# A change to a kernel

A Trainium2 kernel in Tile for eight cores. Each change is traced through the code before it is run; then its result is given, and at the end why.

## The inputs

From the reference program:

~~~python
kernel_name = 'mk_seq_preln_d1_jaxref_r8_f9361c'
~~~

The reference program's inputs, by name, type and shape, before any split over the cores:

~~~text
L0_attn_hidden_states: bfloat16 [4, 512, 512]
L0_attn_q_weight: bfloat16 [512, 512]
L0_attn_q_scale: bfloat16 [512]
L0_attn_k_weight: bfloat16 [128, 512]
L0_attn_k_scale: bfloat16 [128]
L0_attn_v_weight: bfloat16 [128, 512]
L0_attn_v_scale: bfloat16 [128]
L0_attn_o_weight: bfloat16 [512, 512]
L0_attn_o_scale: bfloat16 [512]
L0_ffn_w1: bfloat16 [1792, 512]
L0_ffn_mean_w1: bfloat16 [1792, 512]
L0_ffn_w2: bfloat16 [512, 1792]
L0_ffn_mean_w2: bfloat16 [512, 1792]
L0_ffn_w3: bfloat16 [1792, 512]
L0_ffn_mean_w3: bfloat16 [1792, 512]
~~~

## The kernel

This version passes the check below.

~~~python
from contextlib import ExitStack
import concourse.bass as bass
from concourse import masks, mybir
AX = ("core_a", "core_b", "hbm")
G8 = [list(range(8))]
F32 = mybir.dt.float32
BF = mybir.dt.bfloat16
F16 = mybir.dt.float16
ALU = mybir.AluOpType
ACT = mybir.ActivationFunctionType
X = mybir.AxisListType.X
HID = 512
INTER = 1792
SHI = INTER // 8
MSC = 256.0
TB = 2.0**50
def input_shard_spec():
    return {
        "L0_attn_hidden_states": (("core_a", "core_b"), None, None),
        "L0_attn_o_weight": (AX, None),
        "L0_attn_o_scale": (AX,),
        "L0_ffn_w1": (AX, None),
        "L0_ffn_mean_w1": (AX, None),
        "L0_ffn_w3": (AX, None),
        "L0_ffn_mean_w3": (AX, None),
        "L0_ffn_w2": (AX, None),
        "L0_ffn_mean_w2": (AX, None),
    }
def kernel(tc, ins, outs):
    nc = tc.nc
    out = outs[0]
    A = {k.replace("L0_attn_", "").replace("L0_ffn_", "f_"): v for k, v in ins.items()}
    ENG = mybir.EngineType
    with ExitStack() as es:
        const = es.enter_context(tc.sbuf_pool(name="const", bufs=1))
        wk2 = es.enter_context(tc.sbuf_pool(name="wk2", bufs=2))
        wkp = es.enter_context(tc.sbuf_pool(name="wkp", bufs=10))
        psx = es.enter_context(tc.psum_pool(name="psx", bufs=2))
        psm = es.enter_context(tc.psum_pool(name="psm", bufs=3))
        pss = es.enter_context(tc.psum_pool(name="pss", bufs=1))
        es.enter_context(tc.manual_schedule(engines={ENG.PE, ENG.Activation, ENG.DVE, ENG.Pool, ENG.SP}))
        x = A["hidden_states"]
        x_all = const.tile([128, 4, HID], BF, name="x_all")
        wn = const.tile([128, 6, HID], BF, name="wn")
        xv = x[0].rearrange("(t p) f -> p t f", p=128)
        qv = A["q_weight"][:, :].rearrange("(t p) f -> p t f", p=128)
        scb = const.tile([128, 8], BF, name="scb")
        nc.sync.dma_start(out=x_all[:, 0:2, :], in_=xv[:, 0:2, :])
        nc.scalar.dma_start(out=wn[:, 4, :], in_=A["k_weight"][:, :])
        nc.sync.dma_start(out=x_all[:, 2:4, :], in_=xv[:, 2:4, :])
        nc.sync.dma_start(out=wn[:, 0:2, :], in_=qv[:, 0:2, :])
        nc.scalar.dma_start(out=scb[:, 4:5], in_=A["k_scale"][:].rearrange("(p o) -> p o", o=1))
        nc.sync.dma_start(out=scb[:, 0:4], in_=A["q_scale"][:].rearrange("(t p) -> p t", p=128))
        nc.sync.dma_start(out=wn[:, 2:4, :], in_=qv[:, 2:4, :])
        fw = const.tile([112, 2, 2, HID], BF, name="fw")
        fm = const.tile([112, 2, 2, HID], BF, name="fm")
        for w, nm in ((0, "1"), (1, "3")):
            nc.sync.dma_start(out=fw[:, w, :, :], in_=A["f_w" + nm][:, :].rearrange("(c p) f -> p c f", p=112))
            nc.sync.dma_start(out=fm[:, w, :, :], in_=A["f_mean_w" + nm][:, :].rearrange("(c p) f -> p c f", p=112))
        fw2 = const.tile([128, 896], BF, name="fw2")
        fm2 = const.tile([128, 896], BF, name="fm2")
        nc.sync.dma_start(out=fw2[:], in_=A["f_w2"][:, :].rearrange("h (two f) -> (h two) f", two=2))
        nc.sync.dma_start(out=fm2[:], in_=A["f_mean_w2"][:, :].rearrange("h (two f) -> (h two) f", two=2))
        nc.sync.dma_start(out=wn[:, 5, :], in_=A["v_weight"][:, :])
        nc.sync.dma_start(out=scb[:, 5:6], in_=A["v_scale"][:].rearrange("(p o) -> p o", o=1))
        wo = const.tile([64, HID], BF, name="wo")
        nc.sync.dma_start(out=wo[:], in_=A["o_weight"][:, :])
        nc.sync.dma_start(out=scb[:64, 6:7], in_=A["o_scale"][:].rearrange("(p o) -> p o", o=1))
        wz = const.tile([128, 512], BF, name="wz")
        nc.vector.memset(wz[:].bitcast(F32), 0.0)
        half = const.tile([128, 1], F32, name="half")
        nc.vector.memset(half[:], -0.5)
        selq = const.tile([128, 2, 4, 4, 32], F16, name="selq")
        nc.vector.memset(selq[:].rearrange("p t r j s -> p (t r j s)").bitcast(F32), 0.0)
        selk = const.tile([128, 8, 32], F16, name="selk")
        nc.vector.memset(selk[:].rearrange("p g s -> p (g s)").bitcast(F32), 0.0)
        mpads = []
        for i in range(4):
            mp = const.tile([128, 4, 128], BF, name=f"mpad{i}")
            nc.vector.memset(mp[:].rearrange("p r s -> p (r s)").bitcast(F32), 0.0)
            mpads.append(mp)
        pid = nc.vector.partition_id()
        dume = const.tile([128, 1], F32, name="dume")
        nc.scalar.activation(out=dume[:], in_=half[:], func=ACT.Exp)
        id16 = const.tile([128, 128], F16, name="id16")
        masks.make_identity(nc, id16[:])
        WqT = const.tile([128, 2, 4, 4, 4, 32], F16, name="WqT")
        WkT = const.tile([128, 4, 8, 32], F16, name="WkT")
        nc.gpsimd.memset(WkT[:].rearrange("p k g s -> p (k g) s")[:, :, 16:32].bitcast(F32), 0.0)
        nc.gpsimd.memset(WqT[:].rearrange("p a k r j s -> p (a k r j) s")[:, :, 16:32].bitcast(F32), 0.0)
        idb = const.tile([128, 128], BF, name="idb")
        nc.vector.tensor_copy(out=idb[:], in_=id16[:])
        kb = const.tile([128, 1], F32, name="kb")
        idr = id16[:].rearrange("p (j s) -> p j s", s=32)
        nc.vector.tensor_reduce(out=kb[:], in_=idr[:, :, 16:17], axis=mybir.AxisListType.XY, op=ALU.add)
        nc.vector.tensor_scalar(out=kb[:], in0=kb[:], scalar1=MSC, scalar2=None, op0=ALU.mult)
        nc.vector.tensor_copy(out=selk[:, :, 0:16], in_=id16[:].rearrange("p (g s) -> p g s", s=16))
        for tp in range(2):
            for jl in range(2):
                nc.vector.tensor_copy(out=selq[:, tp, :, 2 * tp + jl, 0:16],
                                      in_=id16[:, jl * 64:(jl + 1) * 64].rearrange("p (r s) -> p r s", s=16))
        for i in range(6):
            wps = psx.tile([128, 512], F32, name="wps", tag="ex")
            nc.tensor.matmul(wps[:], lhsT=wz[:, 0:128], rhs=wz[:], start=True, stop=True)
        xnT = const.tile([128, 4, 512], F16, name="xnT")
        asum = const.tile([128, 8], F32, name="asum")
        cs = const.tile([128, 8], F32, name="cs")
        ch = const.tile([128, 8], F16, name="ch")
        WvT = const.tile([128, 4, 128], F16, name="WvT")
        def stats(xt, nm):
            st = wk2.tile([128, 6], F32, name="st" + nm)
            nc.vector.bn_stats(out=st[:], in_=xt)
            return st
        def rstd2(sts, nm):
            n = len(sts)
            mv = wk2.tile([128, n, 2], F32, name="mv" + nm)
            for i, st in enumerate(sts):
                nc.vector.bn_aggr(out=mv[:, i, :], in_=st[:])
            ve = wk2.tile([128, n], F32, name="ve" + nm)
            nc.vector.tensor_scalar(out=ve[:], in0=mv[:, :, 1], scalar1=1e-5, scalar2=None, op0=ALU.add)
            rs = wk2.tile([128, n], F32, name="rs" + nm)
            nc.gpsimd.tensor_tensor(out=rs[:], in0=ve[:], in1=half[:].to_broadcast([128, n]), op=ALU.pow)
            return mv, rs
        def wabs(t):
            src, n = (wn[:, t, :], 128) if t < 6 else (wo[:], 64)
            junk = wk2.tile([128, HID], BF, name="junk")
            nc.scalar.activation(out=junk[:n], in_=src, func=ACT.Abs, accum_out=asum[:n, t:t + 1])
        def wscale(lo, hi, n=128):
            nc.vector.scalar_tensor_tensor(out=cs[:n, lo:hi], in0=asum[:n, lo:hi], scalar=HID * 1e-8,
                                           in1=scb[:n, lo:hi], op0=ALU.max, op1=ALU.mult)
        idp = idb[:].rearrange("p (j r s) -> p r j s", j=2, r=4)
        def wtrans(t):
            if t == 4:
                tp = psx.tile([128, 4, 128], BF, name="wtp", tag="ex")
                for k in range(4):
                    nc.tensor.transpose(tp[:, k, :], wn[:, t, k * 128:(k + 1) * 128], idb[:])
                nc.scalar.activation(out=WkT[:].rearrange("p k g s -> p (k g) s")[:, :, 0:16],
                                     in_=tp[:].rearrange("p k (e s) -> p (k e) s", s=16), func=ACT.Sign)
            else:
                tp = psx.tile([128, 4, 4, 2, 16], F32, name="wtq", tag="ex")
                for k in range(4):
                    nc.tensor.matmul(tp[:, k], lhsT=wn[:, t, k * 128:(k + 1) * 128], rhs=idp, start=True, stop=True)
                j0 = 2 * (t % 2)
                nc.scalar.activation(out=WqT[:, t // 2].rearrange("p k r j s -> p (k r) j s")[:, :, j0:j0 + 2, 0:16],
                                     in_=tp[:].rearrange("p k r j s -> p (k r) j s"), func=ACT.Sign)
        sgs, Ds = {}, {}
        def wsg(t, dt):
            n = 128 if t < 6 else 64
            src = wn[:, t, :] if t < 6 else wo[:]
            wabs(t)
            sg = const.tile([128, HID], dt, name=f"sg{t}")
            nc.scalar.activation(out=sg[:n], in_=src, func=ACT.Sign)
            sgs[t] = sg
        def wD(t, dt):
            n = 128 if t < 6 else 64
            wscale(t, t + 1, n)
            D = const.tile([128, 128], dt, name=f"D{t}")
            idt = idb if dt == BF else id16
            nc.vector.tensor_scalar(out=D[:n, :n], in0=idt[:n, :n], scalar1=cs[:n, t:t + 1], scalar2=1.0 / HID,
                                    op0=ALU.mult, op1=ALU.mult)
            Ds[t] = D
        def wT(t, dst):
            n = 128 if t < 6 else 64
            tp = psm.tile([128, 4, n], F32, name=f"dtp{t}", tag="mx")
            for k in range(4):
                nc.tensor.matmul(tp[:, k, :], lhsT=sgs[t][:n, k * 128:(k + 1) * 128], rhs=Ds[t][:n, :n], start=True,
                                 stop=True)
            nc.scalar.copy(out=dst[:], in_=tp[:])
        cqk = const.tile([128, 2, 4], F32, name="cqk")
        ckp = const.tile([128, 2], F32, name="ckp")
        def kscale():
            wscale(4, 5)
            nc.vector.tensor_scalar(out=ch[:, 4:5], in0=cs[:, 4:5], scalar1=1.0 / HID, scalar2=None, op0=ALU.mult)
            ps = psm.tile([128, 2], F32, name="ckps", tag="mx")
            for a in range(2):
                nc.tensor.matmul(ps[:, a:a + 1], lhsT=selk[:, 4 * a:4 * a + 4, :].rearrange("p g s -> p (g s)"),
                                 rhs=ch[:, 4:5], start=True, stop=True)
            nc.vector.tensor_copy(out=ckp[:], in_=ps[:])
        def qsc_a(a):
            wscale(2 * a, 2 * a + 2)
            nc.vector.tensor_scalar(out=ch[:, 2 * a:2 * a + 2], in0=cs[:, 2 * a:2 * a + 2], scalar1=1.0 / HID, scalar2=None,
                                    op0=ALU.mult)
        def qsc_b(a):
            ps = psm.tile([128, 4], F32, name="cqps", tag="mx")
            for r in range(4):
                for tp in range(2):
                    nc.tensor.matmul(ps[:, r:r + 1], lhsT=selq[:, tp, r].rearrange("p j s -> p (j s)"),
                                     rhs=ch[:, 2 * a + tp:2 * a + tp + 1], start=tp == 0, stop=tp == 1)
            nc.vector.tensor_scalar(out=cqk[:, a, :], in0=ps[:], scalar1=0.25, scalar2=ckp[:, a:a + 1],
                                    op0=ALU.mult, op1=ALU.mult)
        def xnorm(t, mv, rs, i):
            xn = wk2.tile([128, HID], F16, name="xn")
            nc.vector.tensor_scalar(out=xn[:], in0=x_all[:, t, :], scalar1=mv[:, i, 0:1], scalar2=rs[:, i:i + 1],
                                    op0=ALU.subtract, op1=ALU.mult)
            return xn
        def xtrans(t, xn):
            tp = psm.tile([128, 4, 128], F16, name="tp", tag="mx")
            for k in range(4):
                nc.tensor.transpose(tp[:, k, :], xn[:, k * 128:(k + 1) * 128], id16[:])
            return tp
        def xevac(t, tp, act):
            dst = xnT[:, :, t * 128:(t + 1) * 128]
            if act:
                nc.scalar.copy(out=dst, in_=tp[:])
            else:
                nc.vector.tensor_copy(out=dst, in_=tp[:])
        KT = const.tile([128, 2, 512], F16, name="KT")
        KTm = const.tile([128, 2, 4, 512], F16, name="KTm")
        nc.gpsimd.memset(KTm[:].rearrange("p a j k -> p (a j k)").bitcast(F32), 0.0)
        def kmask(a, js):
            for j in js:
                g = slice(32 * j, 32 * j + 32)
                nc.gpsimd.tensor_copy(out=KTm[g, a, j, :], in_=KT[g, a, :])
        kps = {}
        def kproj(a, pool, tag, ks=(0, 1, 2, 3)):
            if ks[0] == 0:
                kpt = pool.tile([128, 512], F32, name="kps", tag=tag)
                kps[a] = kpt
            ps = kps[a]
            for k in ks:
                nc.tensor.matmul(ps[:], lhsT=WkT[:, k, 4 * a:4 * a + 4, :].rearrange("p j s -> p (j s)"),
                                 rhs=xnT[:, k, :], start=k == 0, stop=k == 3)
            if ks[-1] == 3:
                nc.scalar.activation(out=KT[:, a, :], in_=ps[:], func=ACT.Identity, bias=kb[:])
        QT = const.tile([128, 2, 4, 256], F16, name="QT")
        xo = const.tile([128, 4, 256], F16, name="xo")
        def qproj(a, r, pool, tag):
            ps = pool.tile([128, 256], F32, name="qps", tag=tag)
            for k in range(4):
                nc.tensor.matmul(ps[:], lhsT=WqT[:, a, k, r].rearrange("p j s -> p (j s)"), rhs=xo[:, k, :],
                                 start=k == 0, stop=k == 3)
            nc.scalar.activation(out=QT[:, a, r, :], in_=ps[:], func=ACT.Copy, scale=cqk[:, a, r:r + 1])
        V = const.tile([128, 4, 8, 17], BF, name="V")
        vps = {}
        def vproj(pool, tag, ts):
            if ts[0] == 0:
                vpt = pool.tile([128, 4, 128], F32, name="vps", tag=tag)
                vps[0] = vpt
            ps = vps[0]
            for t in ts:
                for k in range(4):
                    nc.tensor.matmul(ps[:, t, :], lhsT=xnT[:, k, t * 128:(t + 1) * 128], rhs=WvT[:, k, :],
                                     start=k == 0, stop=k == 3)
            if ts[-1] == 3:
                nc.scalar.copy(out=V[:, :, :, 0:16], in_=ps[:].rearrange("p t (g d) -> p t g d", d=16))
        def warm(n):
            for i in range(n):
                wps = psm.tile([128, 512], F32, name="wps2", tag="mx")
                nc.tensor.matmul(wps[:], lhsT=wz[:, 0:128], rhs=wz[:], start=True, stop=True)
        wabs(4)
        wtrans(4)
        warm(2)
        s0 = stats(x_all[:, 0, :], "a")
        s1 = stats(x_all[:, 1, :], "b")
        mv0, rs0 = rstd2([s0, s1], "a")
        s2 = stats(x_all[:, 2, :], "a")
        s3 = stats(x_all[:, 3, :], "b")
        mv1, rs1 = rstd2([s2, s3], "a")
        wtrans(0)
        warm(2)
        wabs(0)
        wabs(1)
        xn0 = xnorm(0, mv0, rs0, 0)
        xn1 = xnorm(1, mv0, rs0, 1)
        tp0 = xtrans(0, xn0)
        tp1 = xtrans(1, xn1)
        xevac(0, tp0, True)
        xevac(1, tp1, True)
        wtrans(1)
        kscale()
        xn2 = xnorm(2, mv1, rs1, 0)
        xn3 = xnorm(3, mv1, rs1, 1)
        tp2 = xtrans(2, xn2)
        tp3 = xtrans(3, xn3)
        xevac(2, tp2, False)
        xevac(3, tp3, False)
        wtrans(2)
        wabs(2)
        kproj(0, psm, "mx")
        nc.vector.tensor_copy(out=xo[:], in_=xnT[:, :, bass.ds((pid % 2) * 256, 256)])
        qsc_a(0)
        qsc_b(0)
        qproj(0, 0, psm, "mx")
        qproj(0, 1, psm, "mx")
        W13 = const.tile([128, 8, INTER], BF, name="W13")
        W2 = const.tile([128, 8, 14, 64], BF, name="W2")
        Wo = const.tile([128, 8, 4, 64], BF, name="Wo")
        sW13 = const.tile([128, 8, SHI], BF, name="sW13")
        sW2 = const.tile([128, 14, 64], BF, name="sW2")
        sWo = const.tile([128, 4, 64], BF, name="sWo")
        every = const.tile([128, 8, 4], F32, name="every")
        d = const.tile([112, 2, 2, HID], BF, name="d")
        d2 = const.tile([128, 896], BF, name="d2")
        co = const.tile([128, 4], F32, name="co")
        sd = const.tile([112, 2, 2, HID], BF, name="sd")
        sd2 = const.tile([128, 896], BF, name="sd2")
        cI = const.tile([128, 3, 128], BF, name="cI")
        flat = lambda ap: ap.rearrange("p c f -> p (c f)")
        ones = const.tile([128, 128], F32, name="ones")
        nc.gpsimd.memset(ones[:], 1.0)
        part = const.tile([128, 4], F32, name="part")
        nc.gpsimd.memset(part[:], 0.0)
        nc.gpsimd.memset(V[:, :, :, 16:17], 1.0)
        def fp_d(w):
            a, b, o, t = (fw[:, w], fm[:, w], d[:, w], sd[:, w]) if w < 2 else (fw2[:], fm2[:], d2[:], sd2[:])
            nc.gpsimd.tensor_tensor(out=o, in0=a, in1=b, op=ALU.subtract)
            nc.gpsimd.tensor_scalar(out=t, in0=o, scalar1=TB, scalar2=TB, op0=ALU.mult, op1=ALU.mult)
        fp_d(0)
        kmask(0, (2, 3, 0, 1))
        fp_d(1)
        fp_d(2)
        pidg = nc.gpsimd.partition_id()
        x_own = const.tile([128, 2, HID], BF, name="x_own")
        def xown():
            nc.gpsimd.tensor_copy(out=x_own[:], in_=x_all[:, bass.ds((pidg % 2) * 2, 2), :])
        def fp_sgn(w):
            t = flat(sd[:, w]) if w < 2 else sd2[:]
            nc.vector.tensor_scalar(out=t, in0=t, scalar1=1.0, scalar2=-1.0, op0=ALU.min, op1=ALU.max)
        def fp_sum():
            ps = psm.tile([128, 3, 128], F32, name="dps", tag="mx")
            for w in range(3):
                dd, ss, n, m = (flat(d[:, w]), flat(sd[:, w]), 112, 8) if w < 2 else (d2[:], sd2[:], 128, 7)
                for c in range(m):
                    nc.tensor.matmul(ps[:, w, :], lhsT=dd[:, c * 128:(c + 1) * 128], rhs=ss[:, c * 128:(c + 1) * 128],
                                     start=c == 0, stop=c == m - 1)
            dg = const.tile([128, 3, 128], F32, name="dg")
            nc.vector.tensor_tensor(out=dg[:], in0=ps[:], in1=id16[:].rearrange("p (o c) -> p o c", o=1).to_broadcast([128, 3, 128]),
                                    op=ALU.mult)
            nc.vector.tensor_reduce(out=part[:, 0:3], in_=dg[:], axis=X, op=ALU.add)
        def fp_x():
            with tc.collective(replica_groups=G8, shared_outs=[every[:]], sems=1) as cc:
                (s0,) = cc.sems
                inc = cc.remote_dma_broadcast_einops(every[:], part[:], remote_sem=s0, repeat="R p f -> S p R f")
                cc.wait_inc(s0, inc, acquire=[every[:]])
        def fp_coef():
            tot = const.tile([128, 4], F32, name="tot")
            nc.vector.tensor_reduce(out=tot[:], in_=every[:].rearrange("p r f -> p f r"), axis=X, op=ALU.add)
            cps = psm.tile([128, 4], F32, name="cps", tag="mx")
            nc.tensor.matmul(cps[:], lhsT=ones[:], rhs=tot[:], start=True, stop=True)
            nc.vector.tensor_scalar(out=co[:], in0=cps[:], scalar1=1.0 / (HID * INTER), scalar2=None, op0=ALU.mult)
            for w in range(3):
                nc.vector.tensor_scalar(out=cI[:, w, :], in0=idb[:], scalar1=co[:, w:w + 1], scalar2=None, op0=ALU.mult)
        def fp_w(w, b):
            tp = psm.tile([128, 2, SHI], F32, name="ftp", tag="mx")
            for kl in range(2):
                k = 2 * b + kl
                for c in range(2):
                    o = tp[:, kl, c * 112:(c + 1) * 112]
                    nc.tensor.matmul(o, lhsT=fm[:, w, c, k * 128:(k + 1) * 128], rhs=idb[:112, :112], start=True, stop=False)
                    nc.tensor.matmul(o, lhsT=sd[:, w, c, k * 128:(k + 1) * 128], rhs=cI[:112, w, :112], start=False, stop=True)
            nc.scalar.copy(out=sW13[:, w * 4 + 2 * b:w * 4 + 2 * b + 2, :], in_=tp[:])
        def fp_w2(lo, hi):
            tp = psm.tile([128, hi - lo, 128], F32, name="ftp2", tag="mx")
            for c in range(lo, hi):
                nc.tensor.matmul(tp[:, c - lo, :], lhsT=fm2[:, c * 128:(c + 1) * 128], rhs=idb[:], start=True, stop=False)
                nc.tensor.matmul(tp[:, c - lo, :], lhsT=sd2[:, c * 128:(c + 1) * 128], rhs=cI[:, 2, :], start=False, stop=True)
            nc.scalar.activation(out=sW2[:].rearrange("p (two c) h -> p two c h", two=2)[:, :, lo:hi, :],
                                 in_=tp[:].rearrange("p c (h two) -> p two c h", two=2), func=ACT.Copy, scale=0.5)
        def fp_gather():
            with tc.collective(replica_groups=G8, shared_outs=[W13[:], W2[:], Wo[:]], sems=3) as cc:
                s0, s1, s2 = cc.sems
                i2 = cc.remote_dma_broadcast_einops(Wo[:].rearrange("p r k h -> p r (k h)"),
                                                    sWo[:].rearrange("p k h -> p (k h)"), remote_sem=s2,
                                                    repeat="R p f -> S p R f")
                i0 = cc.remote_dma_broadcast_einops(W13[:], sW13[:], remote_sem=s0, repeat="R p k i -> S p k (R i)")
                i1 = cc.remote_dma_broadcast_einops(W2[:].rearrange("p r t h -> p r (t h)"),
                                                    sW2[:].rearrange("p t h -> p (t h)"), remote_sem=s1,
                                                    repeat="R p f -> S p R f")
                cc.wait_inc(s2, i2, acquire=[Wo[:]])
                cc.wait_inc(s0, i0, acquire=[W13[:]])
                cc.wait_inc(s1, i1, acquire=[W2[:]])
        Q2 = {}
        units = [(0, 0), (0, 1), (1, 0), (1, 1)]
        MX = 5
        MROW = 3
        def M(step):
            qt, a = units[step // 8]
            i = step % 4
            r = (step % 8) // 4 * 2 + i // 2
            jp = 1 - i % 2
            mp = mpads[qt * 2 + a]
            if step < MX:
                ps2 = psx.tile([128, 2, 512], F32, name="mps2", tag="ex")
            for jl in range(2):
                j = 2 * jp + jl
                if step < MX:
                    ps = ps2[:, jl, :]
                else:
                    ps1 = psm.tile([128, 512], F32, name="mps", tag="mx")
                    ps = ps1[:]
                if step < MROW or step > 8 and step % 2 == 0:
                    g = slice(32 * j, 32 * j + 16)
                    nc.tensor.matmul(ps, lhsT=QT[g, a, r, qt * 128:(qt + 1) * 128], rhs=KT[g, a, :], start=True, stop=True)
                else:
                    nc.tensor.matmul(ps, lhsT=QT[:, a, r, qt * 128:(qt + 1) * 128], rhs=KTm[:, a, j, :], start=True,
                                     stop=True)
                if step >= MX:
                    nc.vector.tensor_reduce(out=mp[:, r, 32 * j + 16:32 * j + 17], in_=ps, axis=X, op=ALU.max,
                                            negate=True)
            if step < MX:
                mo = mp[:, r, :].rearrange("p (j s) -> p j s", s=32)[:, 2 * jp:2 * jp + 2, 16]
                nc.vector.tensor_reduce(out=mo, in_=ps2[:], axis=X, op=ALU.max, negate=True)
        def T(hu):
            qt, a = units[hu // 2]
            rh = hu % 2
            mp = mpads[qt * 2 + a]
            mst = psx.tile([128, 2, 128], BF, name="mst", tag="ex")
            for rl in range(2):
                nc.tensor.transpose(mst[:, rl, :], mp[:, 2 * rh + rl, :], idb[:])
            q2 = wk2.tile([128, 2, 128], F16, name="q2")
            nc.vector.scalar_tensor_tensor(out=q2[:], in0=mst[:], scalar=1.0 / MSC,
                                           in1=QT[:, a, 2 * rh:2 * rh + 2, qt * 128:(qt + 1) * 128], op0=ALU.mult,
                                           op1=ALU.add)
            Q2[hu] = q2
        attn, PT, PVt = {}, {}, {}
        def E(e):
            hu = e // 4
            a = units[hu // 2][1]
            ktp, jp = e % 4 // 2, e % 2
            q2 = Q2[hu]
            ps = psx.tile([128, 2, 2, 256], F32, name="sps", tag="ex")
            for ktl in range(2):
                for jl in range(2):
                    j, kt = 2 * jp + jl, 2 * ktp + ktl
                    nc.tensor.matmul(ps[:, jl, ktl, :], lhsT=KTm[:, a, j, kt * 128:(kt + 1) * 128],
                                     rhs=q2[:], start=True, stop=True)
            p = wkp.tile([128, 2, 2, 2, 128], BF, name="p")
            nc.scalar.activation(out=p[:], in_=ps[:].rearrange("p j k (r q) -> p j k r q", r=2), func=ACT.Exp)
            PT[hu, jp, ktp] = p
        def PV(hu, j):
            a = units[hu // 2][1]
            jp, jl = j // 2, j % 2
            if j == 0:
                pvn = pss.tile([128, 8, 17], F32, name="pv", tag="pv")
                PVt[hu] = pvn
            pv = PVt[hu]
            for rl in range(2):
                for kt in range(4):
                    nc.tensor.matmul(pv[:, j * 2 + rl, :], lhsT=PT[hu, jp, kt // 2][:, jl, kt % 2, rl, :],
                                     rhs=V[:, kt, 4 * a + j, :], start=kt == 0, stop=kt == 3)
        def norm(hu):
            qt, a = units[hu // 2]
            rh = hu % 2
            if qt not in attn:
                atn = wk2.tile([128, HID], BF, name="attn")
                attn[qt] = atn
            at, pv = attn[qt], PVt[hu]
            rec = wk2.tile([128, 8, 1], F32, name="rec")
            nc.vector.reciprocal(out=rec[:], in_=pv[:, :, 16:17])
            ov = at[:, a * 256:a * 256 + 256].rearrange("p (j r d) -> p j r d", r=4, d=16)[:, :, 2 * rh:2 * rh + 2, :]
            nc.vector.tensor_tensor(out=ov, in0=pv[:, :, 0:16].rearrange("p (j r) d -> p j r d", r=2),
                                    in1=rec[:].rearrange("p (j r) o -> p j r o", r=2).to_broadcast([128, 4, 2, 16]),
                                    op=ALU.mult)
        X1, HT, GG, AT, YP = {}, {}, {}, {}, {}
        def tail_a(qt, ks):
            at = attn[qt]
            if ks[0] == 0:
                atn = wk2.tile([128, 4, 128], BF, name="atT")
                AT[qt] = atn
            tp = psm.tile([128, len(ks), 128], BF, name="ttp", tag="mx")
            for i, k in enumerate(ks):
                nc.tensor.transpose(tp[:, i, :], at[:, k * 128:(k + 1) * 128], idb[:])
            nc.scalar.copy(out=AT[qt][:, ks[0]:ks[-1] + 1, :], in_=tp[:])
        def tail_y(qt, ks):
            if ks[0] == 0:
                ypt = psm.tile([128, 8, 64], F32, name="yp", tag="mx")
                YP[qt] = ypt
                nc.tensor.matmul(ypt[:].rearrange("p r h -> p (r h)"), lhsT=idb[:], rhs=x_own[:, qt, :], start=True,
                                 stop=False)
            for k in ks:
                nc.tensor.matmul(YP[qt][:], lhsT=AT[qt][:, k, :], rhs=Wo[:, :, k, :], start=False, stop=k == 3)
        def tail_b(qt):
            yp = YP[qt][:].rearrange("p r h -> p (r h)")
            mv, rs = rstd2([stats(yp, "c")], "c")
            x1 = wk2.tile([128, HID], F32, name="x1")
            nc.scalar.copy(out=x1[:], in_=yp)
            X1[qt] = x1
            return mv, rs
        def tail_c(qt, mv, rs):
            h = wk2.tile([128, HID], BF, name="h")
            nc.vector.tensor_scalar(out=h[:], in0=X1[qt][:], scalar1=mv[:, 0, 0:1], scalar2=rs[:, 0:1],
                                    op0=ALU.subtract, op1=ALU.mult)
            tp = psm.tile([128, 4, 128], BF, name="ttp", tag="mx")
            for k in range(4):
                nc.tensor.transpose(tp[:, k, :], h[:, k * 128:(k + 1) * 128], idb[:])
            hT = wk2.tile([128, 4, 128], BF, name="hT")
            nc.scalar.copy(out=hT[:], in_=tp[:])
            HT[qt] = hT
            G = wk2.tile([128, 14, 128], BF, name="G")
            GG[qt] = G
        def ffn(qt, m):
            hT, G = HT[qt], GG[qt]
            ps = psm.tile([128, 2, 2, 128], F32, name="gu", tag="mx")
            for w in range(2):
                for ml in range(2):
                    it = 2 * m + ml
                    for k in range(4):
                        nc.tensor.matmul(ps[:, w, ml, :], lhsT=W13[:, w * 4 + k, it * 128:(it + 1) * 128],
                                         rhs=hT[:, k, :], start=k == 0, stop=k == 3)
            th = wk2.tile([128, 2, 128], BF, name="th")
            nc.scalar.activation(out=th[:], in_=ps[:, 0], func=ACT.Tanh, scale=0.5)
            sg = wk2.tile([128, 2, 128], F32, name="sgt")
            nc.vector.scalar_tensor_tensor(out=sg[:], in0=th[:], scalar=1.0, in1=ps[:, 0], op0=ALU.add, op1=ALU.mult)
            nc.vector.tensor_tensor(out=G[:, 2 * m:2 * m + 2, :], in0=sg[:], in1=ps[:, 1], op=ALU.mult)
        FO = {}
        def fin_mm(its):
            if its[0] == 0:
                fon = psm.tile([128, 8, 64], F32, name="fo", tag="mx")
                FO[0] = fon
            for it in its:
                nc.tensor.matmul(FO[0][:], lhsT=GG[0][:, it, :], rhs=W2[:, :, it, :], start=it == 0, stop=it == 13)
        of = out[:, :, :].rearrange("b (hf qt q) f -> qt q (b hf) f", hf=2, qt=2)
        def send(qt, o, c0, n):
            oal = const.tile([128, 8, n], BF, name=f"oall{qt}_{c0}")
            with tc.collective(replica_groups=G8, shared_outs=[oal[:]], sems=1) as cc:
                (s0,) = cc.sems
                inc = cc.remote_dma_broadcast_einops(oal[:], o[:], remote_sem=s0, repeat="R p f -> S p R f")
                cc.wait_inc(s0, inc, acquire=[oal[:]])
            nc.sync.dma_start(out=of[qt, :, :, c0:c0 + n], in_=oal[:])
        def fin_out():
            o = const.tile([128, HID], BF, name="o0")
            nc.vector.tensor_tensor(out=o[:], in0=FO[0][:].rearrange("p r h -> p (r h)"), in1=X1[0][:], op=ALU.add)
            send(0, o, 0, HID)
        def fin_parts(parts):
            c0 = 0
            for n in parts:
                fo = psm.tile([128, n // 64, 64], F32, name="foh", tag="mx")
                for it in range(14):
                    nc.tensor.matmul(fo[:], lhsT=GG[1][:, it, :], rhs=W2[:, c0 // 64:(c0 + n) // 64, it, :], start=it == 0,
                                     stop=it == 13)
                o = const.tile([128, n], BF, name=f"oh{c0}")
                nc.vector.tensor_tensor(out=o[:], in0=fo[:].rearrange("p r h -> p (r h)"),
                                        in1=X1[1][:, c0:c0 + n], op=ALU.add)
                send(1, o, c0, n)
                c0 += n
        rest, mr = {}, {}
        LAG = 6
        F = {}
        def at_step(st, *fs):
            F.setdefault(st, []).extend(fs)
        def stash(dct, key, fn):
            dct[key] = fn()
        at_step(0, lambda: qproj(0, 2, psm, "mx"), lambda: wtrans(3), lambda: wabs(3))
        at_step(1, lambda: qproj(0, 3, psm, "mx"), lambda: qsc_a(1), lambda: kproj(1, psm, "mx", (0, 1)), lambda: fp_sgn(0))
        at_step(2, lambda: kproj(1, psm, "mx", (2, 3)), lambda: qsc_b(1), lambda: fp_sgn(1), lambda: kmask(1, range(4)), xown)
        at_step(3, lambda: qproj(1, 0, psm, "mx"))
        at_step(4, lambda: qproj(1, 1, psm, "mx"), lambda: wsg(5, F16), lambda: fp_sgn(2))
        at_step(5, fp_sum, fp_x)
        at_step(6, lambda: wD(5, F16), lambda: wT(5, WvT))
        at_step(7, lambda: vproj(psm, "mx", (0, 1)))
        at_step(8, lambda: vproj(psm, "mx", (2, 3)))
        at_step(9, lambda: qproj(1, 2, psm, "mx"))
        at_step(10, lambda: qproj(1, 3, psm, "mx"))
        at_step(11, fp_coef, lambda: wsg(6, BF))
        at_step(12, lambda: fp_w(0, 0), lambda: wD(6, BF))
        at_step(13, lambda: fp_w(0, 1))
        at_step(14, lambda: fp_w(1, 0))
        at_step(15, lambda: fp_w(1, 1))
        at_step(16, lambda: wT(6, sWo))
        at_step(17, lambda: fp_w2(0, 4))
        at_step(18, lambda: fp_w2(4, 7), fp_gather)
        for hu in range(8):
            o = 4 * hu + LAG
            at_step(o + 4, lambda hu=hu: PV(hu, 0), lambda hu=hu: PV(hu, 1))
            at_step(o + 5, lambda hu=hu: PV(hu, 2), lambda hu=hu: PV(hu, 3))
            at_step(o + 6, lambda hu=hu: norm(hu))
        at_step(25, lambda: tail_a(0, (0, 1, 2, 3)))
        at_step(26, lambda: tail_y(0, (0, 1)))
        at_step(27, lambda: tail_y(0, (2, 3)), lambda: stash(mr, 0, lambda: tail_b(0)))
        at_step(29, lambda: tail_c(0, *mr[0]))
        at_step(32, lambda: ffn(0, 0), lambda: ffn(0, 1))
        at_step(34, lambda: ffn(0, 2))
        at_step(35, lambda: ffn(0, 3))
        at_step(37, lambda: ffn(0, 4))
        at_step(38, lambda: tail_a(1, (0, 1)), lambda: tail_y(1, (0, 1)))
        at_step(39, lambda: ffn(0, 5), lambda: ffn(0, 6))
        at_step(42, lambda: fin_mm(range(0, 2)), lambda: tail_a(1, (2, 3)), lambda: fin_mm(range(2, 4)),
                lambda: tail_y(1, (2, 3)),
                lambda: stash(mr, 1, lambda: tail_b(1)),
                lambda: fin_mm(range(4, 14)), lambda: tail_c(1, *mr[1]), lambda: fin_out())
        for m in range(7):
            at_step(46, lambda m=m: ffn(1, m))
        at_step(47, lambda: fin_parts((256, 256)))
        for st in range(48):
            if st < 32:
                M(st)
            if 0 <= st - LAG < 32:
                E(st - LAG)
            if st % 4 == 0 and 4 <= st <= 32:
                T(st // 4 - 1)
            for f in F.get(st, []):
                f()
~~~

## The check

Each version is built for the chip and then run in the instruction-level simulator with its race detector on. The run must end, and the outputs must be finite and agree with the reference within bounds. A version can fail by a data race, a semaphore race, a deadlock, NaN or inf, wrong values, a read of memory that it has not written, or a refusal by the build. The simulator fills memory that was never written with NaN and refuses most reads of bytes that still belong to an earlier tile. Tile gives a tile its slot at its first write; tiles of one tag take their slots in the order in which the code first writes them, while other ready work may be reordered; a deadlock over slots is found when the kernel is built.

## Change 1, to the kernel above

~~~diff
--- before.py
+++ after.py
@@ -34,9 +34,9 @@
     with ExitStack() as es:
         const = es.enter_context(tc.sbuf_pool(name="const", bufs=1))
         wk2 = es.enter_context(tc.sbuf_pool(name="wk2", bufs=2))
-        wkp = es.enter_context(tc.sbuf_pool(name="wkp", bufs=10))
-        psx = es.enter_context(tc.psum_pool(name="psx", bufs=2))
-        psm = es.enter_context(tc.psum_pool(name="psm", bufs=3))
+        wkp = es.enter_context(tc.sbuf_pool(name="wkp", bufs=20))
+        psx = es.enter_context(tc.psum_pool(name="psx", bufs=3))
+        psm = es.enter_context(tc.psum_pool(name="psm", bufs=4))
         pss = es.enter_context(tc.psum_pool(name="pss", bufs=1))
         es.enter_context(tc.manual_schedule(engines={ENG.PE, ENG.Activation, ENG.DVE, ENG.Pool, ENG.SP}))
         x = A["hidden_states"]
@@ -205,12 +205,10 @@
             else:
                 nc.vector.tensor_copy(out=dst, in_=tp[:])
         KT = const.tile([128, 2, 512], F16, name="KT")
-        KTm = const.tile([128, 2, 4, 512], F16, name="KTm")
-        nc.gpsimd.memset(KTm[:].rearrange("p a j k -> p (a j k)").bitcast(F32), 0.0)
-        def kmask(a, js):
-            for j in js:
-                g = slice(32 * j, 32 * j + 32)
-                nc.gpsimd.tensor_copy(out=KTm[g, a, j, :], in_=KT[g, a, :])
+        KP = const.tile([128, 2, 2, 256], F16, name="KP")
+        def kpair(a):
+            nc.gpsimd.tensor_tensor(out=KP[:, a, 0, :], in0=KT[:, a, 0:256], in1=KT[:, a, 256:512], op=ALU.add)
+            nc.gpsimd.tensor_tensor(out=KP[:, a, 1, :], in0=KT[:, a, 0:256], in1=KT[:, a, 256:512], op=ALU.subtract)
         kps = {}
         def kproj(a, pool, tag, ks=(0, 1, 2, 3)):
             if ks[0] == 0:
@@ -306,7 +304,6 @@
             nc.gpsimd.tensor_tensor(out=o, in0=a, in1=b, op=ALU.subtract)
             nc.gpsimd.tensor_scalar(out=t, in0=o, scalar1=TB, scalar2=TB, op0=ALU.mult, op1=ALU.mult)
         fp_d(0)
-        kmask(0, (2, 3, 0, 1))
         fp_d(1)
         fp_d(2)
         pidg = nc.gpsimd.partition_id()
@@ -369,46 +366,58 @@
                 cc.wait_inc(s2, i2, acquire=[Wo[:]])
                 cc.wait_inc(s0, i0, acquire=[W13[:]])
                 cc.wait_inc(s1, i1, acquire=[W2[:]])
+        shr = pss.tile([128, 512], F32, name="shr")
         Q2 = {}
         units = [(0, 0), (0, 1), (1, 0), (1, 1)]
-        MX = 5
-        MROW = 3
+        AS = 100
+        FIX = {}
+        def assisted(step):
+            return step >= AS and step % 4 == 0
         def M(step):
             qt, a = units[step // 8]
             i = step % 4
             r = (step % 8) // 4 * 2 + i // 2
             jp = 1 - i % 2
             mp = mpads[qt * 2 + a]
-            if step < MX:
-                ps2 = psx.tile([128, 2, 512], F32, name="mps2", tag="ex")
+            pus, abv = [], []
             for jl in range(2):
                 j = 2 * jp + jl
-                if step < MX:
-                    ps = ps2[:, jl, :]
-                else:
-                    ps1 = psm.tile([128, 512], F32, name="mps", tag="mx")
-                    ps = ps1[:]
-                if step < MROW or step > 8 and step % 2 == 0:
-                    g = slice(32 * j, 32 * j + 16)
-                    nc.tensor.matmul(ps, lhsT=QT[g, a, r, qt * 128:(qt + 1) * 128], rhs=KT[g, a, :], start=True, stop=True)
-                else:
-                    nc.tensor.matmul(ps, lhsT=QT[:, a, r, qt * 128:(qt + 1) * 128], rhs=KTm[:, a, j, :], start=True,
-                                     stop=True)
-                if step >= MX:
-                    nc.vector.tensor_reduce(out=mp[:, r, 32 * j + 16:32 * j + 17], in_=ps, axis=X, op=ALU.max,
-                                            negate=True)
-            if step < MX:
-                mo = mp[:, r, :].rearrange("p (j s) -> p j s", s=32)[:, 2 * jp:2 * jp + 2, 16]
-                nc.vector.tensor_reduce(out=mo, in_=ps2[:], axis=X, op=ALU.max, negate=True)
+                g = slice(32 * j, 32 * j + 16)
+                pu = psm.tile([128, 2, 256], F32, name="mps", tag="mx")
+                rhs = KP[g, a].rearrange("p w k -> p (w k)") if assisted(step) else KT[g, a, :]
+                nc.tensor.matmul(pu[:].rearrange("p w k -> p (w k)"), lhsT=QT[g, a, r, qt * 128:(qt + 1) * 128],
+                                 rhs=rhs, start=True, stop=True)
+                pus.append(pu)
+                if assisted(step):
+                    ab = wk2.tile([128, 256], F32, name="ab")
+                    nc.scalar.activation(out=ab[:], in_=pu[:, 1, :], func=ACT.Abs)
+                    abv.append(ab)
+            def fix():
+                for jl in range(2):
+                    c = 32 * (2 * jp + jl) + 16
+                    if abv:
+                        jk = wk2.tile([128, 256], BF, name="jk")
+                        nc.vector.tensor_tensor_reduce(out=jk[:], in0=pus[jl][:, 0, :], in1=abv[jl][:], scale=-0.5,
+                                                       scalar=3.0e38, op0=ALU.add, op1=ALU.min,
+                                                       accum_out=mp[:, r, c:c + 1])
+                    else:
+                        nc.vector.tensor_reduce(out=mp[:, r, c:c + 1], in_=pus[jl][:].rearrange("p w k -> p (w k)"),
+                                                axis=X, op=ALU.max, negate=True)
+            if abv:
+                FIX[step + 1] = fix
+            else:
+                fix()
+            if step in FIX:
+                FIX.pop(step)()
         def T(hu):
             qt, a = units[hu // 2]
             rh = hu % 2
             mp = mpads[qt * 2 + a]
-            mst = psx.tile([128, 2, 128], BF, name="mst", tag="ex")
+            mst = shr[:, 256:384].bitcast(BF).rearrange("p (r q) -> p r q", r=2)
             for rl in range(2):
                 nc.tensor.transpose(mst[:, rl, :], mp[:, 2 * rh + rl, :], idb[:])
             q2 = wk2.tile([128, 2, 128], F16, name="q2")
-            nc.vector.scalar_tensor_tensor(out=q2[:], in0=mst[:], scalar=1.0 / MSC,
+            nc.vector.scalar_tensor_tensor(out=q2[:], in0=mst, scalar=1.0 / MSC,
                                            in1=QT[:, a, 2 * rh:2 * rh + 2, qt * 128:(qt + 1) * 128], op0=ALU.mult,
                                            op1=ALU.add)
             Q2[hu] = q2
@@ -418,25 +427,23 @@
             a = units[hu // 2][1]
             ktp, jp = e % 4 // 2, e % 2
             q2 = Q2[hu]
-            ps = psx.tile([128, 2, 2, 256], F32, name="sps", tag="ex")
+            ps = [psx.tile([128, 2, 256], F32, name="sps", tag="ex") for _ in range(2)]
             for ktl in range(2):
                 for jl in range(2):
                     j, kt = 2 * jp + jl, 2 * ktp + ktl
-                    nc.tensor.matmul(ps[:, jl, ktl, :], lhsT=KTm[:, a, j, kt * 128:(kt + 1) * 128],
-                                     rhs=q2[:], start=True, stop=True)
-            p = wkp.tile([128, 2, 2, 2, 128], BF, name="p")
-            nc.scalar.activation(out=p[:], in_=ps[:].rearrange("p j k (r q) -> p j k r q", r=2), func=ACT.Exp)
-            PT[hu, jp, ktp] = p
+                    g = slice(32 * j, 32 * j + 17)
+                    nc.tensor.matmul(ps[jl][:, ktl, :], lhsT=KT[g, a, kt * 128:(kt + 1) * 128],
+                                     rhs=q2[g].rearrange("p r q -> p (r q)"), start=True, stop=True)
+            for jl in range(2):
+                p = wkp.tile([128, 2, 2, 128], BF, name="p")
+                nc.scalar.activation(out=p[:].rearrange("p k r q -> p k (r q)"), in_=ps[jl][:], func=ACT.Exp)
+                PT[hu, 2 * jp + jl, ktp] = p
         def PV(hu, j):
             a = units[hu // 2][1]
-            jp, jl = j // 2, j % 2
-            if j == 0:
-                pvn = pss.tile([128, 8, 17], F32, name="pv", tag="pv")
-                PVt[hu] = pvn
-            pv = PVt[hu]
+            pv = PVt[hu] = shr[:, 0:136].rearrange("p (m d) -> p m d", d=17)
             for rl in range(2):
                 for kt in range(4):
-                    nc.tensor.matmul(pv[:, j * 2 + rl, :], lhsT=PT[hu, jp, kt // 2][:, jl, kt % 2, rl, :],
+                    nc.tensor.matmul(pv[:, j * 2 + rl, :], lhsT=PT[hu, j, kt // 2][:, kt % 2, rl, :],
                                      rhs=V[:, kt, 4 * a + j, :], start=kt == 0, stop=kt == 3)
         def norm(hu):
             qt, a = units[hu // 2]
@@ -542,7 +549,7 @@
             dct[key] = fn()
         at_step(0, lambda: qproj(0, 2, psm, "mx"), lambda: wtrans(3), lambda: wabs(3))
         at_step(1, lambda: qproj(0, 3, psm, "mx"), lambda: qsc_a(1), lambda: kproj(1, psm, "mx", (0, 1)), lambda: fp_sgn(0))
-        at_step(2, lambda: kproj(1, psm, "mx", (2, 3)), lambda: qsc_b(1), lambda: fp_sgn(1), lambda: kmask(1, range(4)), xown)
+        at_step(2, lambda: kproj(1, psm, "mx", (2, 3)), lambda: qsc_b(1), lambda: fp_sgn(1), lambda: kpair(0), lambda: kpair(1), xown)
         at_step(3, lambda: qproj(1, 0, psm, "mx"))
         at_step(4, lambda: qproj(1, 1, psm, "mx"), lambda: wsg(5, F16), lambda: fp_sgn(2))
         at_step(5, fp_sum, fp_x)
~~~

### Trace

1. Hunks in order.
   - Pools: `wkp` 10 to 20, `psx` 2 to 3, `psm` 3 to 4; `pss` stays 1.
   - `KTm`, its memset and `kmask` go. `KP` [128,2,2,256] F16 and `kpair` come, on Pool.
   - The call `kmask(0, ...)` between `fp_d(0)` and `fp_d(1)` goes.
   - A single `shr` tile in `pss` replaces the `pv` tiles and `mst`.
   - `M` uses row slices of `QT` and `KT` only, into one `mx` tile per j. It gains an assisted branch with `AS = 100`.
   - `E` uses 17-row slices of `KT` and `q2`, two one-bank `ex` tiles and two `p` tiles.
   - `PV` reads `PT[hu, j, kt // 2]` and writes `shr[:, 0:136]`.
   - Step 2 calls `kpair(0)` and `kpair(1)` in place of `kmask(1, ...)`.

2. PSUM space. The old `ex` slot was two banks, set by `mps2` and the old `sps` (1024 fp32). What remains under `ex` is `wps` (512 fp32), `wtp` (1 KiB), `wtq` (4·4·2·16 = 512 fp32) and the new `sps` (512 fp32), so one bank each. The sum is 3 + 4 + 1 = 8 banks, exactly the eight that exist; the largest `mx` tiles (`gu`, `yp`, `vps`, the new `mps`) are 2 KiB. It fits with none left.

3. SBUF. Old `p` was 2048 B × 10, the new one is 1024 B × 20: equal. `KTm` freed 8192 B and `KP` takes 2048 B. `ab` and `jk` are created only when `step >= AS`; M runs for 0 to 31, so they never exist. The total shrinks.

4. Who still needs `KTm`? Its readers were `M` and `E`, both rewritten; no name is left dangling. `KP` is written by Pool and read only under `assisted(step)`, never true. `kpair(1)` reads `KT[:, 1]`, which `kproj(1, ..., (2, 3))` writes earlier in the same step-2 list, and `kpair(0)` follows `kproj(0)`. Operands are all SBUF F16 on the same partitions, legal for GpSimd. Values are small: row 32j+16 gives 512 for the sum and 0 for the difference, so nothing becomes non-finite.

5. Does a 17-row contraction keep the max subtraction? `WkT` has zeros at s = 16..31, so KT rows there hold only the bias `kb`. `kb` is `MSC` where p % 32 == 16, else 0. Thus row 32j+16 is 256 and rows 17 to 31 are 0. `q2` row 32j+16 is mst/256 plus QT's row, which is 0 because `WqT` is zeroed there. The product is 256·(−max/256) = −max. `slice(32 * j, 32 * j + 17)` includes offset 16, so the term is in. Dropped rows contribute zero. M's 16 rows exclude the bias row, as they should; QT is zero there anyway.

6. Shapes in `E`. lhsT is `KT[g, a, kt*128:...]`, [17,128]; rhs is [17,256]; the output `ps[jl][:, ktl, :]` is [128,256]. Both operands start at 32j, one of 0, 32, 64, 96. Exp writes `p` [128, k, (r q)]. `PV` for j, kt reads `PT[hu, j, kt // 2][:, kt % 2, rl, :]`. For e = 3: ktp = 1, jp = 1, keys (0,2,1) and (0,3,1), tiles kt 2 and 3. The index mapping agrees.

7. Row tiles sharing a bank. The Trainium skill's PSUM page says unordered TensorE writes from different row tiles of one tiling mode into one bank and quadrant collide or give wrong sums. In `E` the order is jl 0, 1, 0, 1, with `ps[0]` only from row tile 2jp and `ps[1]` only from 2jp+1. Each is its own one-bank tile. In `M` each j has its own `pu`. A slot passes to another row tile only after its ACT or DVE reader. `warm` tiles have no reader, but they use K = 128 and occupy every row group. `shr` takes only K = 128 writes from T and PV. No pair of different row tiles meets in a bank.

8. Is `shr` safe between PE and DVE? T(hu) runs at 4hu+4, PV(hu) at 4hu+10 and 4hu+11, norm(hu) at 4hu+12. At step 12: T(2) transposes into columns 256:384, DVE forms q2, then norm(0) reads 0:136. Step 14 starts PV(1), which overwrites 0:136 after norm(0) in program order. All are views of one tile, so the write-after-read edge is tracked, and same-bank accesses of two engines within a tensor are serialised. Edges point backward in code order only, so no cycle forms.

9. Could the transposes damage `pv`? The skill's PSUM page says a transpose of 2-byte elements clears the bank's written bits and leaves other data. An open PV accumulation would be hurt. But kt 0..3 are issued back to back inside `PV`, with PE in `manual_schedule`; T is issued at steps divisible by 4, before the F list, while PV sits at remainders 2 and 3. T(2) does clear the bits before norm(0) reads, yet a read takes data, and within `pv` later `start=True` groups already clear the bits of earlier ones. Nothing accumulates there afterwards.

10. Alignment of `mst`: 128 fp32 columns bitcast to 256 BF, split 2 × 128, each run 256 B and even. The transposed pairs land on aligned words. The output dtype matches `mp`'s BF. `norm` reads m = 0..7, and j*2+rl covers 0 to 7 over the four PV calls, so no unwritten bytes are read.

11. Slots in `psm`. M takes two tiles before its reductions. Long-lived tiles beside it: `kps` over steps 1–2, `vps` over 7–8, `yp` over 26–27; that is three of four. At step 42 `yp`, `fo` and `ttp` are live together: three again. A strictly cyclic assignment would have blocked the three-slot original here, so slots come from whatever is free. No shortage appears.

12. Slots in `psx` and `wkp`. E needs two of three `ex` slots, both released by its Exps; the next E takes the third and then one released slot. The `p` tiles: E(e) finds its slots once those of E(e−10) and before are released. For e = 10 that is step 16, while PV(0, 0) and PV(0, 1) ran at step 10. At the tightest, e = 4hu+10 runs at step 4hu+16, against PV at 4hu+11. It holds.

13. M's data. Step 0 needs `QT[:,0,0]` and KT a = 0, emitted before the loop. Step 4 needs r = 2, from the step-0 list; step 8 needs a = 1, r = 0, from step 3; step 12 needs r = 2, from step 9; step 31 needs r = 3, from step 10. `abv` is empty, so `fix()` runs at once and all 512 columns are reduced with `negate=True` into `mp`. T(0) at step 4 sees steps 0 to 3 complete. `FIX` stays empty.

14. Weighing. No certain fault was found. The riskiest new access is `shr` carrying both `mst` and `pv` in one bank; it is closed by both being views of the one `shr` tile and by the unbroken `for kt in range(4)` group. Remaining doubt is over the builder's handling of the bitcast PSUM view. The forecast is that the version should pass.

Verdict before the run: it passes the check (chance of passing: 83 in 100).

### Result

The version passed the check.

## Why change 1 passed

A near version deadlocked:

~~~text
concourse.bass_interp.DeadlockException: Deadlock detected!
Tile mst_696 (needed by I-697, InstMatmult from kernel.py::417) is waiting for a slot of tag 'pv' of pool 'pss' (bufs=1); all of that tag's slots are held by pv_619.
If the tiles on a line above must be live at the same time, raise bufs= for their tag or give some of them another tag.
Core 0, ins I-698, InstMatmult from kernel.py::417 deadlocked waiting for instruction I-697, InstMatmult from kernel.py::417 to start in instruction I-698
Core 0, ins I-700, InstTensorScalarPtr from kernel.py::419 deadlocked waiting for instruction I-698, InstMatmult from kernel.py::417 to complete in instruction I-700
[cut]
~~~

From that version to this one:

~~~diff
--- before.py
+++ after.py
@@ -367,4 +367,5 @@
                 cc.wait_inc(s0, i0, acquire=[W13[:]])
                 cc.wait_inc(s1, i1, acquire=[W2[:]])
+        shr = pss.tile([128, 512], F32, name="shr")
         Q2 = {}
         units = [(0, 0), (0, 1), (1, 0), (1, 1)]
@@ -413,9 +414,9 @@
             rh = hu % 2
             mp = mpads[qt * 2 + a]
-            mst = pss.tile([128, 2, 128], BF, name="mst", tag="pv")
+            mst = shr[:, 256:384].bitcast(BF).rearrange("p (r q) -> p r q", r=2)
             for rl in range(2):
                 nc.tensor.transpose(mst[:, rl, :], mp[:, 2 * rh + rl, :], idb[:])
             q2 = wk2.tile([128, 2, 128], F16, name="q2")
-            nc.vector.scalar_tensor_tensor(out=q2[:], in0=mst[:], scalar=1.0 / MSC,
+            nc.vector.scalar_tensor_tensor(out=q2[:], in0=mst, scalar=1.0 / MSC,
                                            in1=QT[:, a, 2 * rh:2 * rh + 2, qt * 128:(qt + 1) * 128], op0=ALU.mult,
                                            op1=ALU.add)
@@ -440,8 +441,5 @@
         def PV(hu, j):
             a = units[hu // 2][1]
-            if j == 0:
-                pvn = pss.tile([128, 8, 17], F32, name="pv", tag="pv")
-                PVt[hu] = pvn
-            pv = PVt[hu]
+            pv = PVt[hu] = shr[:, 0:136].rearrange("p (m d) -> p m d", d=17)
             for rl in range(2):
                 for kt in range(4):
~~~

The easiest place to break is step 12. T(2) runs there before the F list, so its transposes precede `norm(0)`, the last reader of the `pv` data that PV(0, 0) to PV(0, 3) wrote at steps 10 and 11.

In the near version `mst = pss.tile([128, 2, 128], BF, name="mst", tag="pv")` and `pvn` shared one slot, since `pss` has `bufs=1`. The message says `mst_696` waits for a slot of tag 'pv' held by `pv_619`, and I-700 (InstTensorScalarPtr from kernel.py::419) waits for I-698, which waits for I-697.

Counted from the second hunk's header, line 417 is the transpose and line 419 the `scalar_tensor_tensor`, so these are T's; T(2) is the first T after a `pv` is written. At T(1), step 8, no `pv` had been written. The release needs `norm(0)`, which the code issues on `nc.vector` after that `scalar_tensor_tensor`; the cut part of the message is not shown.

The passing version has `shr = pss.tile([128, 512], F32, name="shr")`, one tile that never rotates. T writes `shr[:, 256:384]` and PV writes `shr[:, 0:136]`, so T needs no release by `norm`. Only backward dependencies remain. The rule, slots given at first write, comes from the stated check and the message.

Sharing the bank is sound because each PV group of four `kt` matmuls is unbroken, so a transpose that clears written bits meets no open sum.

On a chip. No chip run of this version is shown, and a pass in the simulator leaves that open.

The trace in hindsight. The forecast was right. Step 8 decided it: T(2) and norm(0) both fall in step 12, and views of one tile leave only backward edges. It did not name the slot wait that separate tiles would cause.

Step 12 is false: "e = 4hu+10 runs at step 4hu+16, against PV at 4hu+11". Ten before that E is E(4hu), with jp = 0, whose tiles are read by PV at 4hu+10. Counted against E(e−10), the smallest gap is six steps, also for e = 4hu+11 (step 4hu+17 against 4hu+11), so its conclusion stands.

Step 11 inferred free-slot choice from the passing original, a guess about the builder that the build's success supports. The result also settles step 14's doubt over the bitcast PSUM view.

To carry over. When two PSUM values move into a pool tag with one slot, check whether, in code order, the second is written, and read on the engine of the first one's last reader, before that last reader. If so, separate tiles can deadlock, while disjoint columns of one tile need no release, provided no accumulation group is open across a transpose or another `start=True` matmul into that bank, and no different row tiles write into it.
